# A change to a kernel

A Trainium2 kernel in raw Bass. Each change is traced through the code before it is run; then its result is given, and at the end why.

## The inputs

From the reference program:

~~~python
kernel_name = 'mk_seq_postln_d1_jaxref_r8_9eb48a'
~~~

The reference program's inputs, by name, type and shape:

~~~text
L0_attn_hidden_states: float32 [16, 256, 256]
L0_attn_qkv_w: float32 [6144, 256]
L0_attn_out_w: float32 [256, 2048]
L0_attn_gate_w: float32 [2048, 256]
L0_attn_norm_w: float32 [2048]
L0_ffn_gate_w: float32 [256, 64]
L0_ffn_bias: float32 [64]
L0_ffn_w_gate: float32 [64, 256, 96]
L0_ffn_w_up: float32 [64, 256, 96]
L0_ffn_w_down: float32 [64, 96, 256]
L0_ffn_ws_gate: float32 [256, 96]
L0_ffn_ws_up: float32 [256, 96]
L0_ffn_ws_down: float32 [96, 256]
~~~

## The kernel

This version passes the check below. Parts that the changes do not touch are left out, as marked.

~~~python
import concourse.bass as bass
from concourse import mybir
from contextlib import ExitStack
F32 = mybir.dt.float32
F16 = mybir.dt.float16
U32 = mybir.dt.uint32
ALU = mybir.AluOpType
ACT = mybir.ActivationFunctionType
P = 128
SEQS, T, HID = 16, 256, 256
TOK = SEQS * T
HEADS, HD = 32, 64
INNER = HEADS * HD
QH = 4
NQ = HEADS // QH
STEPS = SEQS * NQ
NT = T // P
NC = HID // P
QW, GW, OW = NC * 3 * 256, NC * 256, 2 * HID
PREP = QW + GW + OW
W_SCALE = 1024.0
EPS = 1e-5
EXP, TOPK, GROUPS, TOPG, FF = 64, 6, 8, 4, 96
CAP = 2 * ((2 * 128) * TOPK // EXP)
ROUTE_SCALE = 2.5
# ... lines 26 to 38 stand in the diff
def wait_apart(eng, passed, *waits):
    for sem, v in waits:
        wait(eng, sem, v)
    eng.sem_inc(passed, 1)
class Chain:
    def __init__(self, eng, sem, before, passed=None):
        self.eng, self.sem, self.before, self.n, self.passed = eng, sem, before, 0, passed
    def link(self, instruction):
        self.n += 1
        instruction.then_inc(self.sem, 1)
        if self.passed is None:
            self.eng.wait_ge(self.sem, self.before + self.n)
# ... lines 51 to 63 stand in the diff
        def sem(name):
            return ctx.enter_context(nc.semaphore(name))
        W = sb("W", [P, 2 * NQ * (QW + GW)], F16)
        Wv = W[:, :].rearrange("p (s q n) -> p s q n", s=2, q=NQ)
        Wo = sb("Wo", [P, 2, NQ, OW], F16)
        stage = sb("stage", [P, 2, PREP])
        D = sb("D", [P, NQ, QH * T])
        nw = sb("nw", [P, HEADS // 2])
        xs = sb("xs", [P, NC * T])
        xh = sb("xh", [P, 2 * NC * T], F16)
        xl = sb("xl", [P, 2 * NC * T], F16)
# ... lines 75 to 83 left out
        S = sb("S", [P, QH, T + P])
# ... lines 85 to 87 left out
        sq = sb("sq", [P, 2 * T])
        acc = sb("acc", [P, 2 * T])
        o32 = sb("o32", [P, NT, HID])
        z = sb("z", [P, NT, HID])
# ... lines 92 to 98 stand in the diff
        nmr = sb("nmr", [P, 2, FIN])
        frs = sb("frs", [P, 2, FIN])
        fmv = sb("fmv", [P, 2, FIN, 2])
        xr = sb("xr", [P, NT, ROW])
        x1T = sb("x1T", [P, NC, T])
        wr = sb("wr", [P, NC, EXP])
        wsh = sb("wsh", [P, NC, 2 * FF])
        wsd = sb("wsd", [FF, HID])
        b2 = sb("b2", [P, NT, EXP])
        ident = sb("ident", [P, P])
        triu = sb("triu", [P, T], F16)
        triu32 = sb("triu32", [P, T])
# ... lines 111 to 129 left out
        cumb = sb("cumb", [EXP, T + CAP])
        carry = sb("carry", [EXP, 1])
        vals = sb("vals", [EXP, CAP])
        found = sb("found", [EXP, CAP], U32)
# ... lines 134 to 153 stand in the diff
        W32 = W[:, :].bitcast(F32)
        ring = [W32[:, r * PAIR_W:(r + 1) * PAIR_W] for r in range(RING)]
# ... lines 156 to 163 stand in the diff
        pT, pH, pDn = [pQ, pG], [pK, pS0], [pV, pS1]
        s_dve_passed, s_pool_passed = sem("s_dve_passed"), sem("s_pool_passed")
# ... lines 166 to 176 stand in the diff
        s_xn = sem("s_xn")
        s_q, s_k, s_v, s_g = sem("s_q"), sem("s_k"), sem("s_v"), sem("s_g")
        s_qe, s_ke, s_ve, s_ge = sem("s_qe"), sem("s_ke"), sem("s_ve"), sem("s_ge")
        s_ql = sem("s_ql")
        s_q2 = sem("s_q2")
        s_k2 = sem("s_k2")
        s_S = sem("s_S")
# ... lines 184 to 206 left out
        s_zero = sem("s_zero")
        s_ids, s_idp, s_idx = sem("s_ids"), sem("s_idp"), sem("s_idx")
        s_slots = sem("s_slots")
        s_gcol = sem("s_gcol")
        s_ring = [sem(f"s_ring{i}") for i in range(RING)]
        s_gath = [sem(f"s_gath{i}") for i in range(4)]
# ... lines 213 to 221 stand in the diff
        def has(g):
            return not isinstance(g, int) or 0 <= g < STEPS
        def sequences(eng, step):
            for q in range(NQ):
# ... lines 226 to 231 left out
        def behind(b):
            return not (isinstance(b, int) and b == 0)
        @block.sync
# ... lines 235 to 260 stand in the diff
                    ahead = (b + 1) % SEQS
                    sp.dma_start(xs[:, :].rearrange("p (c n) -> p c n", c=NC),
                                 xT_t[bass.ds(ahead, 1)].rearrange("o p c n -> (o p) c n")).then_inc(s_xin, 16)
                sp.wait_ge(s_z, b)
                sp.dma_start(xn[:, :, :], x_t[bass.ds(b - 1, 1)].rearrange("o p t n -> (o p) t n")).then_inc(s_xn, 16)
                sp.wait_ge(s_bs, b + 1)
                sp.dma_start(base_t[bass.ds(b - 1, 1)].rearrange("o p t n -> (o p) t n"), bs[:, :, :]).then_inc(s_base, 16)
                sp.wait_ge(s_w, b)
                sp.dma_start(rows_t[bass.ds(b - 1, 1)].rearrange("o p t n -> (o p) t n"), xr[:, :, :]).then_inc(s_rows, 16)
            with sp.Fori(1, SEQS) as b:
                sequence(b)
            def load_pair(p, r):
                one = bass.ds(p, 1)
                sp.dma_start(ring[r][:, 0:4 * NC * FF], w_experts[one].rearrange("o p n -> (o p) n")).then_inc(s_ring[r], 16)
                sp.dma_start(ring[r][0:FF, 4 * NC * FF:PAIR_W], w_down[one].rearrange("o p n -> (o p) n")).then_inc(s_ring[r], 16)
            sp.wait_ge(s_g, STEPS)
            for r in range(RING):
                load_pair(r, r)
            sequence(SEQS)
            with sp.Fori(1, PAIRS // RING) as i:
# ... lines 281 to 300 stand in the diff
                for i, (a, m) in enumerate(terms):
                    last = nc.tensor.matmul(dst, a, m, start=(i == 0), stop=(i == len(terms) - 1), **kw)
                return last
            PASSES = [(0, 0), (1, 0), (0, 1)]
            def tokens(b, part, c, t0, n):
                at = (b % 2) * (NC * T) + (c * T + t0)
                return (xh, xl)[part][:, bass.ds(at, n)]
            def weights(part, q, col, n):
                return Wv[:, part, q, col:col + n]
            def transposed(b, q, bank, cols):
                for u in range(2):
                    last = group(bank[:, u * T:(u + 1) * T],
# ... lines 313 to 338 stand in the diff
                    pe.wait_ge(s_k2, h + 1)
                    wait(pe, s_Sm, 2 * h)
                else:
# ... lines 342 to 349 left out
            def attention(q, h):
                pe.wait_ge(s_Sm, 2 * h + 2)
                pe.wait_ge(s_ve, h + 1)
                wait(pe, s_sq, h)
# ... lines 354 to 363 left out
            def output(b, q, h):
                pe.wait_ge(s_yl, h + 1)
                if q == 0:
                    wait(pe, s_oe, b)
# ... lines 368 to 375 left out
            def piece(b, q, h):
                if q in (1, 2, 3, 4, 5, 6):
                    wait(pe, s_sq, h)
# ... lines 379 to 407 left out
                if q == 6:
# ... lines 409 to 411 left out
                    nc.tensor.matmul(pC[0:EXP, P:T], mask[:, 1, :], triu[:, 0:P], start=False, stop=True).then_inc(s_cum, 1)
            def bank_of_attention(b, q):
                if behind(b) and q == 6:
                    pe.wait_ge(s_bs, b + 1)
                elif behind(b) and q >= 2:
# ... lines 417 to 422 stand in the diff
                if has(g):
                    project_q(b, q, g)
                    project_k(b, q, g)
# ... lines 426 to 433 left out
                if has(g - 2):
                    output(b, (q - 2) % NQ, g - 2)
                if has(g - 1):
# ... lines 437 to 448 stand in the diff
                for c in range(NC):
                    last = nc.tensor.transpose(pT[r % 2][:, c * P:c * P + BANDS], xg[:, r, c * P:(c + 1) * P],
                                               ident[0:BANDS, 0:BANDS])
                last.then_inc(s_mT, 1)
            def gate_up(p, r):
                pe.wait_ge(s_xgT, p + 1)
                pe.wait_ge(s_ring[r], 32 * (p // 4 + 1) if isinstance(p, int) else p * 8 + (32 - 8 * r))
                wait(pe, s_mh, p - 1)
# ... lines 457 to 461 left out
            def down(p, r):
                pe.wait_ge(s_mh, p + 1)
                wait(pe, s_wo, p - 1)
# ... lines 465 to 480 left out
            pairs(PAIRS // RING - 1)
            down(PAIRS - 1, RING - 1)
        @block.scalar
# ... lines 484 to 491 stand in the diff
                                                ACT.Copy, scale=nw[:, 2 * Q + u:2 * Q + u + 1])
                last.then_inc(s_wh, 1)
            def act_q(q, g):
                act.wait_ge(s_q, g + 1)
                wait(act, s_q2, g)
                wait(act, s_S, 2 * (g - 1))
                nc.scalar.activation(q32[:, :, :], pQ[:, :].rearrange("p (u n) -> p u n", u=2), ACT.Silu, scale=1 / W_SCALE)
                for e, (a, z_) in enumerate(HALF):
                    src = pQ[a:z_, :].rearrange("p (u n) -> p u n", u=2)
# ... lines 501 to 503 left out
            def act_k(q, g):
                act.wait_ge(s_k, g + 1)
                wait(act, s_k2, g)
# ... lines 507 to 510 left out
                nc.scalar.activation(khB[64:128, :, :], b_, ACT.Silu, scale=1 / W_SCALE).then_inc(s_ke, 1)
            def act_v(q, g):
                act.wait_ge(s_v, g + 1)
                wait(act, s_C, g - 1)
                nc.scalar.activation(v32[q % 2][:, :, :].rearrange("p t n -> p (t n)"), pV[:, :], ACT.Silu,
                                     scale=1 / W_SCALE).then_inc(s_ve, 1)
            def act_gate(q, g):
                act.wait_ge(s_g, g + 1)
                wait(act, s_y, g - 1)
                nc.scalar.activation(gt[q % 2][:, :], pG[:, :], ACT.Tanh, scale=0.5 / W_SCALE).then_inc(s_ge, 1)
            def act_y(h):
                act.wait_ge(s_y, h + 1)
                wait(act, s_D, h)
                nc.scalar.activation(yh[:, :], y32[:, :], ACT.Copy).then_inc(s_yh, 1)
                wait(act, s_acc, h)
                nc.scalar.activation(sq[:, :], pC[:, :], ACT.Square).then_inc(s_sq, 1)
            def piece(b, q):
                if q == 3:
                    act.wait_ge(s_T, b)
                    nc.scalar.activation(x1T[:, :, :].rearrange("p c n -> p (c n)"), pC[:, :], ACT.Copy).then_inc(s_x1T, 1)
                if q == 4:
                    act.wait_ge(s_r, b)
                    nc.scalar.activation(th[:, :, :].rearrange("p t n -> p (t n)"), pC[:, 0:NT * EXP], ACT.Tanh,
                                         scale=0.5).then_inc(s_th, 1)
                if q == 5:
                    act.wait_ge(s_gu, b)
                    nc.scalar.activation(hs[:, :], pC[0:FF, 0:T], ACT.Silu).then_inc(s_hs, 1)
            def step(b, q):
# ... lines 539 to 555 stand in the diff
                act.wait_ge(s_mT, p + 1)
                wait(act, s_mgu, p - 1)
                nc.scalar.activation(xgT[:, r % 2, :, :],
                                     pT[r % 2][:, 0:NC * P].rearrange("p (c n) -> p c n", c=NC)[:, :, 0:BANDS],
                                     ACT.Copy).then_inc(s_xgT, 1)
            def pairs(i):
                for r in range(RING):
# ... lines 563 to 566 left out
                    wait(act, s_mh, p - 1)
                    nc.scalar.activation(mhs[:, r % 2, :], pH[r % 2][0:FF, 0:2 * CAP], ACT.Silu).then_inc(s_mhs, 1)
            evacuate(0, 0)
            pairs(0)
# ... lines 571 to 589 stand in the diff
                    last = nc.vector.scalar_tensor_tensor(Wo[:, 1, Q, cols], stage[:, i, a:a + HID],
                                                          nw[:, 2 * Q + u:2 * Q + u + 1], Wo[:, 0, Q, cols],
                                                          ALU.mult, ALU.subtract)
                last.then_inc(s_wl, 1)
            def gate(q, h):
                dve.wait_ge(s_C, h + 1)
                dve.wait_ge(s_ge, h + 1)
                nc.vector.scalar_tensor_tensor(y32[:, :], gt[q % 2][:, :], 1.0, pC[:, :], ALU.add, ALU.mult).then_inc(s_y, 1)
            def low_y(h):
                dve.wait_ge(s_yh, h + 1)
                nc.vector.tensor_tensor(yl[:, :], y32[:, :], yh[:, :], ALU.subtract).then_inc(s_yl, 1)
            def low_q(q, g):
# ... lines 602 to 604 left out
                nc.vector.tensor_tensor(l[64:128, :, 1, :], q32[64:128, :, :], h[64:128, :, 1, :], ALU.subtract).then_inc(s_ql, 1)
# ... lines 606 to 608 left out
            def low_k(q, g):
                dve.wait_ge(s_ke, g + 1)
                k = k2[q % 2]
                nc.vector.tensor_tensor(k[64:128, :, 0, :], k32[0:64, :, :], k[0:64, :, 0, :], ALU.subtract)
                nc.vector.tensor_tensor(k[64:128, :, 1, :], k32[64:128, :, :], khB[64:128, :, :], ALU.subtract).then_inc(s_k2, 1)
# ... lines 614 to 620 stand in the diff
                                        d[:, :, 0:P], ALU.mult).then_inc(s_Sm, 1)
            def norm_sums(b):
                f = (2 * W_SCALE) ** 2
                dve.wait_ge(s_ss, b)
                nc.vector.tensor_scalar(ssv[:, :], pC[:, 0:NT], f / INNER, f * EPS, ALU.mult, ALU.add).then_inc(s_sse, 1)
            def residual(b):
                chain = Chain(dve, s_ln1, LN1_LINKS * (b - 1), s_dve_passed)
                dve.wait_ge(s_oe, b)
                dve.wait_ge(s_rstd1, b)
                dve.wait_ge(s_xn, 16 * b)
                for t in range(NT):
                    last = nc.vector.scalar_tensor_tensor(z[:, t, :], o32[:, t, :], rstd1[:, t:t + 1], xn[:, t, :], ALU.mult, ALU.add)
# ... lines 633 to 642 stand in the diff
                nc.vector.tensor_copy(ssv[:, :], vv[:, 0:NT]).then_inc(s_var, 1)
                assert chain.n == LN1_LINKS
            def normed(b):
# ... lines 646 to 652 left out
            def route_scores(b):
                chain = route["chain"] = Chain(dve, s_route, ROUTE_LINKS * (b - 1), s_dve_passed)
# ... lines 655 to 661 left out
            def route_groups(b):
                chain = route["chain"]
# ... lines 664 to 673 left out
            def route_experts(b):
                chain = route["chain"]
# ... lines 676 to 686 left out
            def route_weights(b):
                chain = route["chain"]
# ... lines 689 to 699 left out
            def evacuate_output(b):
                dve.wait_ge(s_D, 8 * b)
                nc.vector.tensor_copy(o32[:, :, :].rearrange("p t n -> p (t n)"), pO[:, :]).then_inc(s_oe, 1)
            def add_shared(b):
                dve.wait_ge(s_dn, b)
                dve.wait_ge(s_base, 16 * b)
                nc.vector.tensor_tensor(bs[:, :, :], pC[:, :].rearrange("p (t n) -> p t n", t=NT), xr[:, :, 0:HID],
                                        ALU.add).then_inc(s_bs, 1)
            def running_counts(b):
                dve.wait_ge(s_cum, b)
                nc.vector.tensor_scalar(cumb[:, 0:T], pC[0:EXP, 0:T], carry[:, 0:1], None, ALU.add).then_inc(s_cume, 1)
# ... lines 711 to 714 left out
            def fill_slots(b):
                chain = Chain(dve, s_find, FIND_LINKS * (b - 1), s_dve_passed)
                chain.link(nc.vector.tensor_copy(carry[:, :], cumb[:, T - 1:T]))
# ... lines 718 to 728 stand in the diff
                        evacuate_output(b)
                        residual(b)
                    if q == 4:
                        route_scores(b)
                    if q == 5:
                        dve.wait_ge(s_hs, b)
                        nc.vector.tensor_tensor(hT[:, :], hs[:, :], pC[0:FF, T:2 * T], ALU.mult).then_inc(s_h, 1)
# ... lines 736 to 752 left out
                if has(g - 1):
                    decayed(b, (q - 1) % NQ, g - 1, 0)
                if has(g):
# ... lines 756 to 761 stand in the diff
            nc.vector.memset(zeros[:, :], 0.0).then_inc(s_init, 1)
# ... lines 763 to 796 stand in the diff
                for r in range(RING):
                    p = RING * i + r
                    dve.wait_ge(s_mhs, p + 1)
# ... lines 800 to 806 stand in the diff
                        gather_column(p + 3, (r + 3) % 4)
            for p in range(3):
                gather_column(p, p)
            pairs(0)
            with dve.Fori(1, PAIRS // RING - 1) as i:
# ... lines 812 to 837 stand in the diff
                at = (b % 2) * (NC * T)
                waits = [(s_xin, 16 * (b + 1))]
                if not (isinstance(b, int) and b < 2):
                    waits.append((s_g, NQ * (b - 1)))
                wait_apart(pool, s_pool_passed, *waits)
                nc.gpsimd.tensor_copy(xh[:, bass.ds(at, NC * T)], xs[:, :]).then_inc(s_xh, 1)
                pool.wait_ge(s_xh, b + 1)
                nc.gpsimd.tensor_tensor(xl[:, bass.ds(at, NC * T)], xs[:, :], xh[:, bass.ds(at, NC * T)], ALU.subtract).then_inc(s_x, 1)
            def add_squares(b, q, h):
                if q == 0:
                    wait_apart(pool, s_pool_passed, (s_sq, h + 1), (s_ss, b))
                    nc.gpsimd.tensor_copy(acc[:, :], sq[:, :]).then_inc(s_acc, 1)
                else:
                    pool.wait_ge(s_sq, h + 1)
                    pool.wait_ge(s_acc, h)
                    nc.gpsimd.tensor_tensor(acc[:, :], acc[:, :], sq[:, :], ALU.add).then_inc(s_acc, 1)
            def step(b, q):
                g = b * NQ + q
                last_b = isinstance(b, int) and b == SEQS
                if behind(b) and q == 2:
# ... lines 858 to 860 left out
                    nc.gpsimd.tensor_tensor(rstd2[:, 0:NT], vv[:, 0:NT], mhalf[:, 0:NT], ALU.pow).then_inc(s_rstd2, 1)
                if has(g - 2):
                    add_squares(b, (q - 2) % NQ, g - 2)
                if q == 3 and not last_b:
# ... lines 865 to 872 stand in the diff
                nc.gpsimd.indirect_dma_start(xg[:, r, :], None, grows[:, :],
                                             bass.IndirectOffsetOnAxis(ap=gcol[:, r:r + 1], axis=0)).then_inc(s_gath[r], 16)
            def pairs(i):
                for r in range(RING):
# ... lines 877 to 886 stand in the diff
            pool.wait_ge(s_base, 16 * (SEQS + 1))
            pool.wait_ge(s_zero, 16)
            pairs(0)
# ... lines 890 to 896 stand in the diff
    import numpy as np
    import concourse.bacc as bacc
# ... lines 899 to 905 stand in the diff
    slope = (slope * np.float32(1.0 - 0 / (32 - 1 + 1e-05) + 1e-05)).astype(np.float32)
    dist = np.arange(T)[None, :] - np.arange(P)[:, None]
    decay = np.where(dist >= 0, np.exp(-slope.astype(np.float64)[:, None, None] * np.maximum(dist, 0)), 0.0).astype(np.float32)
# ... lines 909 to 916 stand in the diff
        "x": x,
        "xT": x.T,
        "wprep": np.concatenate([qkv, gate, wout], axis=2),
# ... lines 920 to 923 left out
        "w_router": by_chunk(a["L0_ffn_gate_w"]),
        "bias2": np.broadcast_to(a["L0_ffn_bias"][None, None, :], (P, NT, EXP)),
        "w_shared": by_chunk(np.concatenate([a["L0_ffn_ws_gate"], a["L0_ffn_ws_up"]], axis=1)),
# ... lines 927 to 933 stand in the diff
    aps = {k: nc.dram_tensor(k, v.shape, mybir.dt.from_np(v.dtype), kind="ExternalInput").ap() for k, v in arrays.items()}
    out = nc.dram_tensor("out", (TOK, HID), F32, kind="ExternalOutput").ap()
    block_kernel(nc, **aps, out=out)
    r = run_bass_kernel_spmd(nc, [arrays], core_ids=[0])
    return r.results[0]["out"].reshape(SEQS, T, HID)
~~~

## The check

Each version is built for the chip and then run in the instruction-level simulator with its race detector on. The run must end, and the outputs must be finite and agree with the reference within bounds. A version can fail by a data race, a semaphore race, a deadlock, NaN or inf, wrong values, a read of memory that it has not written, or a refusal by the build. The simulator fills memory that was never written with NaN and refuses most reads of bytes that still belong to an earlier tile.

## Change 1, to the kernel above

~~~diff
--- before.py
+++ after.py
@@ -26,13 +26,23 @@
 PAIRS = EXP // 2
 ROW = HID + EXP
 BANDS = 112
-DUMMY = 64
+BAND = 64
 NEG = -1e30
 FAR = 8192.0
 RING = 4
 PAIR_W = 2 * 2 * NC * FF + 2 * HID
 FIN = 4
-LN1_LINKS, ROUTE_LINKS, FIND_LINKS, FIN_LINKS = 3, 14, 5, 3
+FINALS = TOK // P // FIN
+LN1_LINKS, ROUTE_LINKS, FIND_LINKS = 3, 14, 5
+PARTS = 4
+PART = NC * 256
+EARLY = 2
+def parts_split(quad, part):
+    steps = PARTS + 1 if quad < EARLY else 2
+    before = quad * (PARTS + 1) if quad < EARLY else EARLY * (PARTS + 1) + (quad - EARLY) * 2
+    return before + (part + 1 if quad < EARLY else (1 if part < PARTS else steps))
+def split_ranges(quad):
+    return [(i * PART, (i + 1) * PART) for i in range(PARTS)] if quad < EARLY else [(0, PARTS * PART)]
 def wait(eng, sem, value):
     if not (isinstance(value, int) and value <= 0):
         eng.wait_ge(sem, value)
@@ -51,13 +61,13 @@
         else:
             wait_apart(self.eng, self.passed, (self.sem, self.before + self.n))
 def block_kernel(nc, x, xT, wprep, normw, decay, eye, tri, w_router, bias2, w_shared, w_shared_down,
-                 w_experts, w_down, pair_pick, out):
+                 w_experts, w_down, slot_consts, out):
     grows = nc.dram_tensor("gather_rows", (TOK, ROW), F32, kind="Internal").ap()
-    sums = [nc.dram_tensor(f"sums{i}", (TOK + DUMMY, HID), F32, kind="Internal").ap() for i in range(2)]
+    sums = nc.dram_tensor("sums", (2 * TOK + P, HID), F32, kind="Internal").ap()
     x_t = x.rearrange("(b t p) n -> b p t n", t=NT, p=P)
     xT_t = xT.rearrange("(c p) (b n) -> b p c n", p=P, b=SEQS)
     rows_t = grows.rearrange("(b t p) n -> b p t n", t=NT, p=P)
-    base_t = sums[0][0:TOK, :].rearrange("(b t p) n -> b p t n", t=NT, p=P)
+    base_t = sums[0:TOK, :].rearrange("(b t p) n -> b p t n", t=NT, p=P)
     with ExitStack() as ctx:
         def sb(name, shape, dt=F32):
             return ctx.enter_context(nc.sbuf_tensor(f"sb_{name}", shape, dt))
@@ -92,7 +102,7 @@
         ssv = sb("ssv", [P, NT])
         rstd1 = sb("rstd1", [P, NT])
         mhalf = sb("mhalf", [P, FIN])
-        st6 = sb("st6", [P, FIN, 6])
+        st6 = sb("st6", [P, 2, FIN, 6])
         mv = sb("mv", [P, FIN, 2])
         vv = sb("vv", [P, FIN])
         rstd2 = sb("rstd2", [P, FIN])
@@ -134,20 +144,23 @@
         foundf = sb("foundf", [EXP, CAP])
         pen = sb("pen", [EXP, CAP])
         cand = sb("cand", [EXP, CAP])
-        ids = sb("ids", [EXP, CAP])
-        idsg = sb("idsg", [EXP, CAP])
+        ids = sb("ids", [EXP, BAND])
+        idsg = sb("idsg", [EXP, BAND])
+        idss = sb("idss", [EXP, BAND])
         first = sb("first", [EXP, 1])
-        dummy = sb("dummy", [EXP, CAP])
-        pick = sb("pick", [EXP, 2 + PAIRS])
+        slotc = sb("slotc", [EXP, 3 + PAIRS + BAND])
+        pick, pairof, region, dummy = (slotc[:, 0:2], slotc[:, 2:2 + PAIRS], slotc[:, 2 + PAIRS:3 + PAIRS],
+                                       slotc[:, 3 + PAIRS:3 + PAIRS + BAND])
+        bandg = sb("bandg", [EXP, BANDS])
         bands = sb("bands", [EXP, BANDS])
         gidx = sb("gidx", [BANDS, PAIRS], U32)
-        sidx = sb("sidx", [CAP, EXP], U32)
+        sidx = sb("sidx", [BANDS, PAIRS], U32)
         gcol = sb("gcol", [BANDS, 4], U32)
-        scol = sb("scol", [CAP, 4, 2], U32)
-        zeros = sb("zeros", [P, 512])
+        scol = sb("scol", [BANDS, 4], U32)
+        zeros = sb("zeros", [P, HID])
         flat = stage[:, :, :].rearrange("p s n -> p (s n)")
         xg = flat[0:BANDS, 0:4 * ROW].rearrange("p (s n) -> p s n", s=4)
-        wo = flat[0:CAP, 1280:2304].rearrange("p (s e n) -> p s e n", s=2, e=2)
+        wo = flat[0:BANDS, 1280:1792].rearrange("p (s n) -> p s n", s=2)
         xgT = flat[:, 2304:2752].rearrange("p (s c n) -> p s c n", s=2, c=NC)
         mhs = flat[0:FF, 2752:2944].rearrange("p (s n) -> p s n", s=2)
         mh = flat[0:FF, 2944:3136].rearrange("p (s n) -> p s n", s=2)
@@ -156,8 +169,10 @@
         ring_gu = [s[:, 0:4 * NC * FF].rearrange("p (e g c f) -> p e g c f", e=2, g=2, c=NC) for s in ring]
         ring_d = [s[0:FF, 4 * NC * FF:PAIR_W].rearrange("p (e n) -> p e n", e=2) for s in ring]
         D1 = D[:, :, :].rearrange("p q n -> p (q n)")
-        f0 = [D1[:, r * 1024:(r + 1) * 1024].rearrange("p (k n) -> p k n", k=FIN) for r in range(4)]
-        f1 = [D1[:, (4 + r) * 1024:(5 + r) * 1024].rearrange("p (k n) -> p k n", k=FIN) for r in range(4)]
+        CHUNK = FIN * HID
+        f0 = [D1[:, c * CHUNK:(c + 1) * CHUNK].rearrange("p (k n) -> p k n", k=FIN) for c in range(FINALS)]
+        behind_ring = W32[:, RING * PAIR_W:RING * PAIR_W + FINALS * CHUNK]
+        f1 = [behind_ring[:, c * CHUNK:(c + 1) * CHUNK].rearrange("p (k n) -> p k n", k=FIN) for c in range(FINALS)]
         pQ, pK, pV, pG, pS0, pS1, pC, pO = [
             ctx.enter_context(nc.psum_tensor(n, [P, 512], F32))
             for n in ("pQ", "pK", "pV", "pG", "pS0", "pS1", "pC", "pO")]
@@ -166,11 +181,12 @@
         s_const = sem("s_const")
         s_init = sem("s_init")
         s_tri = sem("s_tri")
-        s_nw = sem("s_nw")
+        s_nwin, s_nw = sem("s_nwin"), sem("s_nw")
         s_mhalf = sem("s_mhalf")
+        s_part = [sem(f"s_part{i}") for i in range(PARTS)]
         s_stage = [sem(f"s_stage{i}") for i in range(2)]
-        s_wh = sem("s_wh")
-        s_wl = sem("s_wl")
+        s_decay = [sem(f"s_decay{i}") for i in range(2)]
+        s_wh, s_wl = sem("s_wh"), sem("s_wl")
         s_xin = sem("s_xin")
         s_xh = sem("s_xh")
         s_x = sem("s_x")
@@ -213,9 +229,9 @@
         s_mT, s_xgT = sem("s_mT"), sem("s_xgT")
         s_mgu, s_mhs, s_mh = sem("s_mgu"), sem("s_mhs"), sem("s_mh")
         s_md, s_wo = sem("s_md"), sem("s_wo")
-        s_sc = [sem(f"s_sc{i}") for i in range(2)]
-        s_fl = [sem(f"s_fl{i}") for i in range(4)]
-        s_fin = sem("s_fin")
+        s_sc = sem("s_sc")
+        s_fl = [sem(f"s_fl{i}") for i in range(FINALS)]
+        s_fadd, s_fst, s_fag = sem("s_fadd"), sem("s_fst"), sem("s_fag")
         s_fv, s_frs, s_nm, s_fo, s_out = sem("s_fv"), sem("s_frs"), sem("s_nm"), sem("s_fo"), sem("s_out")
         block = ctx.enter_context(nc.Block())
         HALF = [(0, 64), (64, 128)]
@@ -235,26 +251,32 @@
         def _(sp):
             def load_weights(Q):
                 if Q >= 2:
-                    sp.wait_ge(s_wl, Q - 1)
+                    sp.wait_ge(s_wl, parts_split(Q - 2, PARTS))
                 sp.dma_start(stage[:, Q % 2, :], wprep[Q]).then_inc(s_stage[Q % 2], 16)
-                sp.dma_start(D[:, Q, :], decay[Q]).then_inc(s_stage[Q % 2], 16)
+            def load_decays(Q):
+                sp.dma_start(D[:, Q, :], decay[Q]).then_inc(s_decay[Q % 2], 16)
             sp.dma_start(xs[:, :].rearrange("p (c n) -> p c n", c=NC), xT_t[0]).then_inc(s_xin, 16)
-            sp.dma_start(nw[:, :], normw).then_inc(s_const, 16)
-            load_weights(0)
+            for i in range(PARTS):
+                sp.dma_start(stage[:, 0, i * PART:(i + 1) * PART], wprep[0][:, i * PART:(i + 1) * PART]).then_inc(s_part[i], 16)
+            sp.dma_start(nw[:, :], normw).then_inc(s_nwin, 16)
+            sp.dma_start(stage[:, 0, PARTS * PART:PREP], wprep[0][:, PARTS * PART:PREP]).then_inc(s_stage[0], 16)
             load_weights(1)
+            load_decays(0)
+            load_decays(1)
             small = [(ident[:, :], eye), (triu32[:, :], tri), (wr[:, :, :], w_router), (b2[:, :, :], bias2),
-                     (wsh[:, :, :], w_shared), (wsd[:, :], w_shared_down), (pick[:, :], pair_pick)]
+                     (wsh[:, :, :], w_shared), (wsd[:, :], w_shared_down), (slotc[:, :], slot_consts)]
             for dst, src in small:
                 sp.dma_start(dst, src).then_inc(s_const, 16)
             sp.wait_ge(s_x, 1)
             sp.dma_start(xs[:, :].rearrange("p (c n) -> p c n", c=NC), xT_t[1]).then_inc(s_xin, 16)
             for Q in range(2, NQ):
                 load_weights(Q)
+                load_decays(Q)
             sp.wait_ge(s_init, 1)
-            sp.dma_start(sums[1][0:TOK, :].rearrange("(p k) n -> p (k n)", p=P).rearrange("p (r m) -> p r m", m=512),
-                         zeros[:, :].unsqueeze(1).broadcast_to([P, TOK * HID // P // 512, 512])).then_inc(s_zero, 16)
+            sp.dma_start(sums[TOK:2 * TOK, :].rearrange("(p k) n -> p (k n)", p=P).rearrange("p (r m) -> p r m", m=HID),
+                         zeros[:, :].unsqueeze(1).broadcast_to([P, TOK // P, HID])).then_inc(s_zero, 16)
             for i, opened in enumerate((s_rows, s_base)):
-                sp.dma_start(sums[i][TOK:TOK + DUMMY, :], zeros[0:DUMMY, 0:HID]).then_inc(opened, 16)
+                sp.dma_start(sums[2 * TOK + BAND * i:2 * TOK + BAND * (i + 1), :], zeros[0:BAND, 0:HID]).then_inc(opened, 16)
             def sequence(b):
                 if not (isinstance(b, int) and b == SEQS):
                     sp.wait_ge(s_x, b + 1)
@@ -281,20 +303,15 @@
                 for r in range(RING):
                     sp.wait_ge(s_md, RING * (i - 1) + r + 1)
                     load_pair(RING * i + r, r)
-            parts = [a[0:TOK, :].rearrange("(p c k) n -> c p k n", p=P, k=FIN) for a in (*sums, out)]
-            for i in range(2):
-                sp.wait_ge(s_sc[i], 16 * PAIRS)
-            chunks = TOK // P // FIN
-            for c in range(chunks + 3):
-                if c < chunks:
-                    if c >= 4:
-                        sp.wait_ge(s_out, 16 * (c - 3))
-                    sp.dma_start(f0[c % 4], parts[0][c]).then_inc(s_fl[c % 4], 16)
-                    sp.dma_start(f1[c % 4], parts[1][c]).then_inc(s_fl[c % 4], 16)
-                if c >= 3:
-                    sp.wait_ge(s_fo, c - 2)
-                    sp.dma_start(parts[2][c - 3], f1[(c - 3) % 4]).then_inc(s_out, 16)
-            sp.wait_ge(s_out, 16 * chunks)
+            parts = [a.rearrange("(p c k) n -> c p k n", p=P, k=FIN) for a in (sums[0:TOK, :], sums[TOK:2 * TOK, :], out)]
+            sp.wait_ge(s_sc, 16 * PAIRS)
+            for c in range(FINALS):
+                sp.dma_start(f0[c], parts[0][c]).then_inc(s_fl[c], 16)
+                sp.dma_start(f1[c], parts[1][c]).then_inc(s_fl[c], 16)
+            for c in range(FINALS):
+                sp.wait_ge(s_fo, c + 1)
+                sp.dma_start(parts[2][c], f1[c]).then_inc(s_out, 16)
+            sp.wait_ge(s_out, 16 * FINALS)
         @block.tensor
         def _(pe):
             def group(dst, terms, **kw):
@@ -313,26 +330,31 @@
                                  [(weights(w, q, cols(c) + u * P, P), tokens(b, t, c, 0, T))
                                   for c in range(NC) for w, t in PASSES])
                 return last
+            def weights_split(b, q, part):
+                if isinstance(b, int) and b == 0:
+                    pe.wait_ge(s_wl, parts_split(q, part))
             def project_q(b, q, g):
-                if isinstance(b, int):
-                    pe.wait_ge(s_wl, q + 1)
+                weights_split(b, q, 0)
                 if q == 0:
                     pe.wait_ge(s_x, b + 1)
                 wait(pe, s_qe, g)
-                transposed(b, q, pQ, lambda c: c * 768).then_inc(s_q, 1)
+                transposed(b, q, pQ, lambda c: c * 256).then_inc(s_q, 1)
             def project_k(b, q, g):
+                weights_split(b, q, 1)
                 wait(pe, s_ke, g)
-                transposed(b, q, pK, lambda c: c * 768 + 256).then_inc(s_k, 1)
+                transposed(b, q, pK, lambda c: PART + c * 256).then_inc(s_k, 1)
             def project_v(b, q, g):
+                weights_split(b, q, 2)
                 wait(pe, s_ve, g)
                 for t in range(NT):
                     last = group(pV[:, t * T:(t + 1) * T],
-                                 [(tokens(b, tk, c, t * P, P), weights(w, q, c * 768 + 512, QH * HD))
+                                 [(tokens(b, tk, c, t * P, P), weights(w, q, 2 * PART + c * 256, QH * HD))
                                   for c in range(NC) for w, tk in PASSES])
                 last.then_inc(s_v, 1)
             def project_gate(b, q, g):
+                weights_split(b, q, 3)
                 wait(pe, s_ge, g)
-                transposed(b, q, pG, lambda c: QW + c * 256).then_inc(s_g, 1)
+                transposed(b, q, pG, lambda c: 3 * PART + c * 256).then_inc(s_g, 1)
             def scores(q, h, u):
                 if u == 0:
                     pe.wait_ge(s_q2, h + 1)
@@ -417,6 +439,9 @@
                     pe.wait_ge({2: s_sse, 3: s_x1T, 4: s_th, 5: s_h, 7: s_cume}[q], b)
             def step(b, q):
                 g = b * NQ + q
+                if isinstance(b, int) and b == 0 and q == 2:
+                    pe.wait_ge(s_const, 16 * 7)
+                    pe.wait_ge(s_tri, 1)
                 if isinstance(b, int) and b == SEQS and q >= 2:
                     piece(b, q, STEPS)
                     return
@@ -437,12 +462,11 @@
                     scores((q - 1) % NQ, g - 1, 1)
                 if behind(b):
                     piece(b, q, g - 1)
-            pe.wait_ge(s_const, 16 * 8)
-            pe.wait_ge(s_tri, 1)
             sequences(pe, step)
             pe.wait_ge(s_ids, 1)
-            nc.tensor.matmul(pC[0:BANDS, 0:PAIRS], bands[:, :], pick[:, 2:2 + PAIRS], start=True, stop=True)
-            nc.tensor.matmul(pO[0:CAP, 0:EXP], ids[:, :], ident[0:EXP, 0:EXP], start=True, stop=True).then_inc(s_idp, 1)
+            for dst, a in ((pC, bandg), (pO, bands)):
+                last = nc.tensor.matmul(dst[0:BANDS, 0:PAIRS], a[:, :], pairof, start=True, stop=True)
+            last.then_inc(s_idp, 1)
             def transpose_rows(p, r):
                 pe.wait_ge(s_gath[r], 16 * (p // 4 + 1) if isinstance(p, int) else p * 4 + (16 - 4 * r))
                 wait(pe, s_xgT, p - 1)
@@ -484,8 +508,15 @@
         def _(act):
             def split_weights(Q):
                 i = Q % 2
-                act.wait_ge(s_stage[i], 32 * (Q // 2 + 1))
-                nc.scalar.activation(Wv[:, 0, Q, :], stage[:, i, 0:QW + GW], ACT.Copy, scale=W_SCALE)
+                if Q > 0:
+                    act.wait_ge(s_stage[i], 16 * (Q // 2 + 1))
+                for n, (a, z_) in enumerate(split_ranges(Q)):
+                    if Q == 0:
+                        act.wait_ge(s_part[n], 16)
+                    nc.scalar.activation(Wv[:, 0, Q, a:z_], stage[:, i, a:z_], ACT.Copy, scale=W_SCALE).then_inc(s_wh, 1)
+                if Q == 0:
+                    act.wait_ge(s_stage[i], 16)
+                    act.wait_ge(s_nw, 1)
                 for u in range(2):
                     a = QW + GW + u * HID
                     last = nc.scalar.activation(Wo[:, 0, Q, u * HID:(u + 1) * HID], stage[:, i, a:a + HID],
@@ -539,17 +570,21 @@
                 g = b * NQ + q
                 if behind(b):
                     piece(b, q)
-                if isinstance(b, int) and b == 0 and q + 1 < NQ:
+                first = isinstance(b, int) and b == 0
+                if first and 0 < q < NQ - 1:
                     split_weights(q + 1)
                 if has(g):
                     act_q(q, g)
+                if first and q == 0:
+                    split_weights(1)
                 if has(g - 2):
                     act_y(g - 2)
                 if has(g):
                     act_k(q, g)
                     act_v(q, g)
                     act_gate(q, g)
-            act.wait_ge(s_nw, 1)
+            act.wait_ge(s_xin, 16)
+            nc.scalar.activation(xh[:, 0:NC * T], xs[:, :], ACT.Copy).then_inc(s_xh, 1)
             split_weights(0)
             sequences(act, step)
             def evacuate(p, r):
@@ -571,19 +606,21 @@
             with act.Fori(1, PAIRS // RING - 1) as i:
                 pairs(i)
             pairs(PAIRS // RING - 1)
-            for c in range(TOK // P // FIN):
+            for c in range(FINALS):
                 act.wait_ge(s_nm, c + 1)
                 for k in range(FIN):
-                    last = nc.scalar.activation(f1[c % 4][:, k, :], f0[c % 4][:, k, :], ACT.Identity,
+                    last = nc.scalar.activation(f1[c][:, k, :], f0[c][:, k, :], ACT.Identity,
                                                 scale=frs[:, c % 2, k:k + 1], bias=nmr[:, c % 2, k:k + 1])
                 last.then_inc(s_fo, 1)
         @block.vector
         def _(dve):
             def split_weights(Q):
                 i = Q % 2
-                dve.wait_ge(s_wh, Q + 1)
-                nc.vector.scalar_tensor_tensor(Wv[:, 1, Q, :], stage[:, i, 0:QW + GW], W_SCALE, Wv[:, 0, Q, :],
-                                               ALU.mult, ALU.subtract)
+                for n, (a, z_) in enumerate(split_ranges(Q)):
+                    dve.wait_ge(s_wh, parts_split(Q, n))
+                    nc.vector.scalar_tensor_tensor(Wv[:, 1, Q, a:z_], stage[:, i, a:z_], W_SCALE, Wv[:, 0, Q, a:z_],
+                                                   ALU.mult, ALU.subtract).then_inc(s_wl, 1)
+                dve.wait_ge(s_wh, parts_split(Q, PARTS))
                 for u in range(2):
                     a = QW + GW + u * HID
                     cols = slice(u * HID, (u + 1) * HID)
@@ -614,7 +651,7 @@
             def decayed(b, q, h, u):
                 dve.wait_ge(s_S, 2 * h + u + 1)
                 if isinstance(b, int) and u == 0 and b == 0:
-                    dve.wait_ge(s_stage[q % 2], 32 * (q // 2 + 1))
+                    dve.wait_ge(s_decay[q % 2], 16 * (q // 2 + 1))
                 d = D[:, q, :].rearrange("p (h n) -> p h n", h=QH)[:, 2 * u:2 * u + 2, :]
                 nc.vector.tensor_tensor(S[:, 2 * u:2 * u + 2, 0:T], pS0[:, :].rearrange("p (h n) -> p h n", h=2), d, ALU.mult)
                 nc.vector.tensor_tensor(S[:, 2 * u:2 * u + 2, T:T + P], pS1[:, 0:2 * P].rearrange("p (h n) -> p h n", h=2),
@@ -633,10 +670,10 @@
                 last.then_inc(s_z, 1)
                 dve.wait_ge(s_z, b + 1)
                 for t in range(NT):
-                    last = nc.vector.bn_stats(st6[:, t, :], z[:, t, :])
+                    last = nc.vector.bn_stats(st6[:, 0, t, :], z[:, t, :])
                 chain.link(last)
                 for t in range(NT):
-                    last = nc.vector.bn_aggr(mv[:, t, :], st6[:, t, :])
+                    last = nc.vector.bn_aggr(mv[:, t, :], st6[:, 0, t, :])
                 chain.link(last)
                 last = nc.vector.tensor_scalar(vv[:, 0:NT], mv[:, 0:NT, 1], EPS, None, ALU.add)
                 chain.link(last)
@@ -718,11 +755,16 @@
                 chain.link(nc.vector.tensor_copy(foundf[:, :], found[:, :]))
                 chain.link(nc.vector.tensor_scalar(pen[:, :], foundf[:, :], float(T), FAR, ALU.is_ge, ALU.mult))
                 chain.link(nc.vector.scalar_tensor_tensor(cand[:, :], foundf[:, :], first[:, 0:1], pen[:, :], ALU.add, ALU.add))
-                nc.vector.tensor_tensor(ids[:, :], ids[:, :], cand[:, :], ALU.min)
+                nc.vector.tensor_tensor(ids[:, 0:CAP], ids[:, 0:CAP], cand[:, :], ALU.min)
                 chain.link(nc.vector.tensor_scalar(first[:, :], first[:, :], float(T), None, ALU.add))
                 assert chain.n == FIND_LINKS, chain.n
             def step(b, q):
                 g = b * NQ + q
+                if isinstance(b, int) and b == 0 and q == 1:
+                    dve.wait_ge(s_const, 16 * 7)
+                    nc.vector.tensor_copy(triu[:, :], triu32[:, :]).then_inc(s_tri, 1)
+                    dve.wait_ge(s_mhalf, 2)
+                    nc.vector.tensor_copy(cumb[:, T:T + CAP], vals[:, :])
                 if behind(b):
                     if q == 2:
                         norm_sums(b)
@@ -756,6 +798,8 @@
                     low_k(q, g)
                 if has(g - 1):
                     decayed(b, (q - 1) % NQ, g - 1, 1)
+                if isinstance(b, int) and b == SEQS and q == 1:
+                    nc.vector.memset(flat[0:BANDS, 1280:1792], 0.0)
                 if behind(b) and q == 7:
                     fill_slots(b)
                     route_weights(b)
@@ -763,34 +807,33 @@
             nc.vector.memset(z[:, :, :], 0.0).then_inc(s_z, 1)
             nc.vector.memset(bs[:, :, :], 0.0).then_inc(s_bs, 1)
             for a, value in ((ones[:, :], 1.0), (gs[:, :, :], NEG), (carry[:, :], 0.0), (first[:, :], 0.0),
-                             (bands[:, :], 0.0), (ids[:, :], 4 * FAR)):
+                             (ids[:, :], 4 * FAR)):
                 nc.vector.memset(a, value)
-            dve.wait_ge(s_const, 16 * 8)
+            dve.wait_ge(s_xh, 1)
+            nc.vector.tensor_tensor(xl[:, 0:NC * T], xs[:, :], xh[:, 0:NC * T], ALU.subtract).then_inc(s_x, 1)
+            dve.wait_ge(s_nwin, 16)
             nc.vector.tensor_scalar(nw[:, :], nw[:, :], W_SCALE, None, ALU.mult).then_inc(s_nw, 1)
-            nc.vector.tensor_copy(triu[:, :], triu32[:, :]).then_inc(s_tri, 1)
-            dve.wait_ge(s_mhalf, 3)
-            nc.vector.tensor_copy(cumb[:, T:T + CAP], vals[:, :])
             split_weights(0)
             sequences(dve, step)
             chain = Chain(dve, s_slots, 0)
-            chain.link(nc.vector.tensor_tensor(ids[:, :], ids[:, :], dummy[:, :], ALU.min))
+            nc.vector.scalar_tensor_tensor(idss[:, :], ids[:, :], region, dummy, ALU.add, ALU.min)
             chain.link(nc.vector.tensor_scalar(idsg[:, :], ids[:, :], float(TOK - 1), None, ALU.min))
-            for e in range(2):
-                last = nc.vector.tensor_scalar(bands[:, 64 * e:64 * e + CAP], idsg[:, :], pick[:, e:e + 1], None, ALU.mult)
+            for dst, src in ((bandg, idsg), (bands, idss)):
+                for e, (a, z_) in enumerate(((0, BAND), (BAND, BANDS))):
+                    last = nc.vector.tensor_scalar(dst[:, a:z_], src[:, 0:z_ - a], pick[:, e:e + 1], None, ALU.mult)
             last.then_inc(s_ids, 1)
             dve.wait_ge(s_idp, 1)
             nc.vector.tensor_copy(gidx[:, :], pC[0:BANDS, 0:PAIRS])
-            nc.vector.tensor_copy(sidx[:, :], pO[0:CAP, 0:EXP]).then_inc(s_idx, 1)
+            nc.vector.tensor_copy(sidx[:, :], pO[0:BANDS, 0:PAIRS]).then_inc(s_idx, 1)
             dve.wait_ge(s_idx, 1)
             def gather_column(p, r):
                 nc.vector.tensor_copy(gcol[:, r:r + 1], gidx[:, bass.ds(p, 1)]).then_inc(s_gcol, 1)
             def weigh(p, r):
                 dve.wait_ge(s_md, p + 1)
+                wait(dve, s_sc, 16 * (p - 1))
                 for e in range(2):
-                    wait(dve, s_sc[e], 16 * (p - 1))
-                for e in range(2):
-                    a = 64 * e
-                    last = nc.vector.tensor_scalar(wo[:, r % 2, e, :], pDn[r % 2][a:a + CAP, 0:HID],
+                    a = BAND * e
+                    last = nc.vector.tensor_scalar(wo[a:a + CAP, r % 2, :], pDn[r % 2][a:a + CAP, 0:HID],
                                                    xg[a:a + CAP, r, bass.ds(2 * p + (HID + e), 1)], None, ALU.mult)
                 last.then_inc(s_wo, 1)
             def pairs(i):
@@ -800,7 +843,7 @@
                     wait(dve, s_md, p - 1)
                     nc.vector.tensor_tensor(mh[:, r % 2, :], mhs[:, r % 2, :], pH[r % 2][0:FF, 2 * CAP:4 * CAP],
                                             ALU.mult).then_inc(s_mh, 1)
-                    nc.vector.tensor_copy(scol[:, r, :], sidx[:, bass.ds(2 * p, 2)])
+                    nc.vector.tensor_copy(scol[:, r:r + 1], sidx[:, bass.ds(p, 1)])
                     if not (isinstance(p, int) and p == 0):
                         weigh(p - 1, (r - 1) % RING)
                     if not (isinstance(p, int) and p + 3 >= PAIRS):
@@ -812,26 +855,31 @@
                 pairs(i)
             pairs(PAIRS // RING - 1)
             weigh(PAIRS - 1, RING - 1)
-            chunks = TOK // P // FIN
-            chain = Chain(dve, s_fin, 0)
-            for c in range(chunks + 1):
-                if c < chunks:
-                    dve.wait_ge(s_fl[c % 4], 32 * (c // 4 + 1))
+            for c in range(FINALS + 2):
+                if c < FINALS:
+                    dve.wait_ge(s_fl[c], 32)
+                    nc.vector.tensor_tensor(f0[c], f0[c], f1[c], ALU.add).then_inc(s_fadd, 1)
+                if 1 <= c <= FINALS:
+                    dve.wait_ge(s_fst, c)
+                    if c >= 3:
+                        dve.wait_ge(s_fo, c - 2)
+                    for k in range(FIN):
+                        last = nc.vector.bn_aggr(fmv[:, (c - 1) % 2, k, :], st6[:, (c - 1) % 2, k, :])
+                    last.then_inc(s_fag, 1)
+                if c < FINALS:
+                    dve.wait_ge(s_fadd, c + 1)
+                    for k in range(FIN):
+                        last = nc.vector.bn_stats(st6[:, c % 2, k, :], f0[c][:, k, :])
+                    last.then_inc(s_fst, 1)
+                if 1 <= c <= FINALS:
+                    dve.wait_ge(s_fag, c)
                     if c >= 2:
-                        dve.wait_ge(s_fo, c - 1)
-                    chain.link(nc.vector.tensor_tensor(f0[c % 4], f0[c % 4], f1[c % 4], ALU.add))
-                    for k in range(FIN):
-                        last = nc.vector.bn_stats(st6[:, k, :], f0[c % 4][:, k, :])
-                    chain.link(last)
-                    for k in range(FIN):
-                        last = nc.vector.bn_aggr(fmv[:, c % 2, k, :], st6[:, k, :])
-                    chain.link(last)
-                if c >= 1:
-                    dve.wait_ge(s_frs, c)
-                    nc.vector.scalar_tensor_tensor(nmr[:, (c - 1) % 2, :], fmv[:, (c - 1) % 2, :, 0], -1.0, frs[:, (c - 1) % 2, :],
+                        dve.wait_ge(s_frs, c - 1)
+                    nc.vector.tensor_scalar(vv[:, :], fmv[:, (c - 1) % 2, :, 1], EPS, None, ALU.add).then_inc(s_fv, 1)
+                if c >= 2:
+                    dve.wait_ge(s_frs, c - 1)
+                    nc.vector.scalar_tensor_tensor(nmr[:, c % 2, :], fmv[:, c % 2, :, 0], -1.0, frs[:, c % 2, :],
                                                    ALU.mult, ALU.mult).then_inc(s_nm, 1)
-                if c < chunks:
-                    nc.vector.tensor_scalar(vv[:, :], fmv[:, c % 2, :, 1], EPS, None, ALU.add).then_inc(s_fv, 1)
         @block.gpsimd
         def _(pool):
             def split_tokens(b):
@@ -865,8 +913,6 @@
                     split_tokens(b + 1)
             nc.gpsimd.memset(mhalf[:, :], -0.5).then_inc(s_mhalf, 1)
             nc.gpsimd.iota(vals[:, :], [[1, CAP]], base=1, channel_multiplier=0, allow_small_or_imprecise_dtypes=True).then_inc(s_mhalf, 1)
-            nc.gpsimd.iota(dummy[:, :], [[1, CAP]], base=TOK, channel_multiplier=0, allow_small_or_imprecise_dtypes=True).then_inc(s_mhalf, 1)
-            split_tokens(0)
             sequences(pool, step)
             def gather(p, r):
                 wait_apart(pool, s_pool_passed, (s_gcol, p + 1), (s_wo, p - 3))
@@ -877,10 +923,9 @@
                     p = RING * i + r
                     if not (isinstance(p, int) and p + 3 >= PAIRS):
                         gather(p + 3, (r + 3) % 4)
-                    for e in range(2):
-                        wait_apart(pool, s_pool_passed, (s_wo, p + 1), (s_sc[e], 16 * p))
-                        nc.gpsimd.indirect_dma_start(sums[e][:, :], bass.IndirectOffsetOnAxis(ap=scol[:, r, e:e + 1], axis=0),
-                                                     wo[:, r % 2, e, :], None, compute_op=ALU.add).then_inc(s_sc[e], 16)
+                    wait_apart(pool, s_pool_passed, (s_wo, p + 1), (s_sc, 16 * p))
+                    nc.gpsimd.indirect_dma_start(sums[:, :], bass.IndirectOffsetOnAxis(ap=scol[:, r:r + 1], axis=0),
+                                                 wo[:, r % 2, :], None, compute_op=ALU.add).then_inc(s_sc, 16)
             pool.wait_ge(s_rows, 16 * (SEQS + 1))
             for p in range(3):
                 gather(p, p)
@@ -890,7 +935,7 @@
             with pool.Fori(1, PAIRS // RING - 1) as i:
                 pairs(i)
             pairs(PAIRS // RING - 1)
-            for c in range(TOK // P // FIN):
+            for c in range(FINALS):
                 pool.wait_ge(s_fv, c + 1)
                 nc.gpsimd.tensor_tensor(frs[:, c % 2, :], vv[:, :], mhalf[:, :], ALU.pow).then_inc(s_frs, 1)
 def kernel(**inputs):
@@ -899,7 +944,7 @@
     from concourse.bass_utils import run_bass_kernel_spmd
     a = {k: np.asarray(v) for k, v in inputs.items()}
     x = np.ascontiguousarray(a["L0_attn_hidden_states"]).reshape(TOK, HID)
-    qkv = a["L0_attn_qkv_w"].reshape(NQ, QH, 3, HD, NC, P).transpose(0, 5, 4, 2, 1, 3).reshape(NQ, P, QW)
+    qkv = a["L0_attn_qkv_w"].reshape(NQ, QH, 3, HD, NC, P).transpose(0, 5, 2, 4, 1, 3).reshape(NQ, P, QW)
     gate = a["L0_attn_gate_w"].reshape(NQ, QH * HD, NC, P).transpose(0, 3, 2, 1).reshape(NQ, P, GW)
     wout = a["L0_attn_out_w"].reshape(HID, NQ, 2, P).transpose(1, 3, 2, 0).reshape(NQ, P, OW)
     slope = ((1.0 / 2.0 ** (8.0 / HEADS)) ** (np.arange(HEADS, dtype=np.float32) + np.float32(1.0))).astype(np.float32)
@@ -909,8 +954,9 @@
     decay = decay.reshape(NQ, QH, P, T).transpose(0, 2, 1, 3).reshape(NQ, P, QH * T)
     tri = np.concatenate([np.triu(np.ones((P, P), np.float32)), np.ones((P, T - P), np.float32)], axis=1)
     e = np.arange(EXP)
-    pair_pick = np.concatenate([(e[:, None] % 2 == np.arange(2)[None, :]),
-                                (e[:, None] // 2 == np.arange(PAIRS)[None, :])], axis=1).astype(np.float32)
+    slot_consts = np.concatenate([e[:, None] % 2 == np.arange(2)[None, :], e[:, None] // 2 == np.arange(PAIRS)[None, :],
+                                  TOK * (e[:, None] % 2), 2 * TOK + BAND * (e[:, None] % 2) + np.arange(BAND)[None, :]],
+                                 axis=1).astype(np.float32)
     by_chunk = lambda w: w.reshape(NC, P, -1).transpose(1, 0, 2)
     gu = np.stack([a["L0_ffn_w_gate"], a["L0_ffn_w_up"]], axis=1).reshape(PAIRS, 2, 2, NC, P, FF)
     arrays = {
@@ -927,7 +973,7 @@
         "w_shared_down": a["L0_ffn_ws_down"],
         "w_experts": gu.transpose(0, 4, 1, 2, 3, 5).reshape(PAIRS, P, 4 * NC * FF),
         "w_down": a["L0_ffn_w_down"].reshape(PAIRS, 2, FF, HID).transpose(0, 2, 1, 3).reshape(PAIRS, FF, 2 * HID),
-        "pair_pick": pair_pick,
+        "slot_consts": slot_consts,
     }
     arrays = {k: np.ascontiguousarray(v) for k, v in arrays.items()}
     nc = bacc.Bacc("TRN2", target_bir_lowering=False, num_devices=1)
~~~

### Trace

1. The diff, in its order.
- Constants: BAND=64, FINALS=8, PART=512, `parts_split`, `split_ranges`. FIN_LINKS goes.
- DRAM: `sums` becomes one tensor of 8320 rows.
- SBUF: `st6` doubled. New `idss`, `slotc`, `bandg`. `sidx`, `scol` and `wo` go to 112 partitions, `zeros` to 256 columns. `f0`/`f1` get 8 slots each.
- Semaphores: `s_nwin`, `s_part[4]`, `s_decay[2]`, one `s_sc`, `s_fl[8]`, `s_fadd`, `s_fst`, `s_fag`.
- SP: weight load 0 is cut into parts, decay loads get their own semaphores, finals load without slot reuse.
- PE: waits per part, new column layout, const wait moved to q=2, two index matmuls.
- ACT: partial splits, `xh` for b=0, `split_weights(1)` after `act_q`.
- DVE: `xl` for b=0, partial splits, slot arithmetic, memset of `wo`, final loop re-pipelined.
- Pool: one scatter per pair, no `split_tokens(0)`.
- Host: qkv transpose, `slot_consts`.

2. Do the split counts agree? ACT increments `s_wh` 4+1 times for Q=0 and Q=1, then 1+1 for each later Q. `parts_split(0,0..4)` is 1..5, Q=1 gives 6..10, Q=2 gives 11 and 12, Q=7 gives 21 and 22. DVE increments `s_wl` in the same pattern. `split_ranges` ends at 2048 = QW+GW. The counts agree.

3. Is the new layout right? The transpose (0,5,2,4,1,3) gives columns `j*512 + c*256 + head*64 + hd`. PE reads q at `c * 256`, k at `PART + c * 256`, v at `2 * PART + c * 256`, gate at `3 * PART` = 1536 = QW. Each matches.

4. Does PE read `Wo` of quad 7 before its low half lands? PE waits at most for 21, while `Wo` completes at 22. `output` first runs `pe.wait_ge(s_yl, h + 1)`, here 8, and DVE issues `low_y(7)` after split 7, since it depends on projections made from that split. The skill's VectorE queue is strict FIFO, so this is covered.

5. Tokens of b=0. ACT waits `s_xin` 16, writes `xh`, `s_xh`=1. DVE waits for that, writes `xl`, `s_x`=1. SP reloads `xs` only after `s_x`≥1, so both readers are finished. Pool's `split_tokens(1)` waits `s_xin` 32, then makes `s_xh`=2. The increments of both semaphores are ordered.

6. `nw` and constants. DVE waits `s_nwin` 16, scales `nw`, increments `s_nw`, and ACT waits for that before `Wo`. `small` has 7 loads, and the waits are for 16*7, the total. `s_tri` comes from DVE's q=1 and PE waits at q=2, with no cycle. `s_mhalf` has two increments left and the wait is 2.

7. Decay loads. SP issues `load_decays(0)` and `load_decays(1)`, later `load_weights(Q)` and then `load_decays(Q)` for Q=2..7. Each does `.then_inc(s_decay[Q % 2], 16)`, so decays 0, 2, 4 and 6 share `s_decay[0]`. DVE waits `dve.wait_ge(s_decay[q % 2], 16 * (q // 2 + 1))`, 16 for q=0. Question: must decay 0 have landed before decay 2 is issued? SP's waits between them are `s_x`≥1 and `s_wl`≥5.

8. What stands behind `s_wl`≥5: DVE's split of quad 0, which needs `s_wh` 5. That needs `s_part[0..3]`, `s_stage[0]`≥16 and `s_nw`. None carries a decay increment. Before the change, ACT waited `s_stage[i]` at `32 * (Q // 2 + 1)`, and that 32 included the decay DMA, so the next use of the semaphore was ordered. Removing decay from that count removed the order.

9. Could DVE itself close it? The only printed wait on `s_decay` is in `decayed`, which for quad 0 runs at step q=1 after `s_S`. Scores of quad 0 require projections that require `s_wl`≥1..4, and the fifth `s_wl` comes from the end of the same `split_weights(0)`, called before `sequences(dve, step)`. So SP can pass `s_wl`≥5 before DVE reaches the wait for decay 0.

10. Decay 0 (512 KiB) and decay 2 can therefore be in flight together on one semaphore. The DMA page of the Trainium skill says that engines finish independently and that a wait can be filled by a later DMA's early completions when two in-flight DMAs share a semaphore. It also says that the issuing queue gives no completion order. By the count of `s_decay[0]` alone, the wait for 16 could be met by increments of decay 2 while part of `D[:, 0, :]` is unwritten. The middle trip is alike: for Q=4 SP waits `s_wl` 12, which involves `s_stage[0]` 32 and no decay 2 completion. Decays 1, 3, 5 and 7 have the same gap. The neighbouring loads, split into `s_part[i]` one per DMA, do not have it.

11. Slot indices. `idss` = min(ids + region, dummy). A real id below 4096 becomes at most 8191, below dummy 8192. An unfilled slot is at least 8448, so dummy wins (at most 8319). Rows are unique within a scatter: even expert in region 0, odd in region 1, padding in distinct dummy rows. `slotc` is 2+32+1+64 = 99 columns, as on the host. `bands` and `bandg` are written over all 112 columns.

12. Padding rows 48..63 of `wo`: who writes them? The memset of `flat[0:BANDS, 1280:1792]` at b=SEQS, q=1. The weight splits are long over by then, and `weigh` follows on the same engine behind DVE's wait for `s_idp`, which PE raises only after `s_ids`, an increment that DVE makes after the memset. `weigh(p)` waits `s_sc` 16*(p-1), which frees slot p%2. The scatters are serial by `s_sc` 16*p.

13. Finals. `f0` takes 8192 columns of D. `f1` ends at 5120+8192 = 13312 of 16384. c=0: add, stats. c=1: aggregate 0, stats 1, `s_fv`=1. c=2: waits `s_frs` 1, `s_nm`=1. c=3: waits `s_fo` 1 before reusing slot 0. c=8: waits `s_fo` 6, reachable since `s_nm`=6 was set at c=7. c=9: waits `s_frs` 8, `s_nm`=8. It ends without a cycle, and `vv` is rewritten only after `s_frs` c-1.

14. Zero fill: 32 repeats of 256 columns over 128 partitions cover 4096 rows. The two dummy blocks cover 8192..8319. Pool waits `s_zero`, `s_rows` and `s_base` before the first scatter.

15. Weighing. Arithmetic, layout, space and the final loop close. The remaining fault is the shared `s_decay` pair: two unordered DMAs can meet one wait, first at DVE's wait for 16 in step b=0, q=1. A stale read of `D` would be its consequence, so the semaphore race ranks first. The doubt left is whether the detector treats DMAs of one issuing queue as ordered. The forecast is a semaphore race.

Verdict before the run: it fails with a semaphore race (chance of passing: 27 in 100).

### Result

The version failed with a data race.

~~~text
RaceCondition: Single-core race (core 0)
READ(sb_D) without proper synchronization with prior op WRITE(sb_D) that updates s_decay1 to 64, but this READ only waited on s_decay1 >= 48. The prior op is SDMA packets on HWDGE queue of SP (qSPDynamicHW) engines 0,1,2,3,4,5,6,7,8,9,10,11,12,13,14,15 (#29 on engine 0).
Prior Instruction I-88 :  SP DMACopy out=[dt.float32@sb_D_set+7168:[[8192, 128], [1, 1024]]] in=[dt.float32@decay_set+917504:[[1024, 128], [1, 1024]]] queue=qSPDynamicHW mode=Copy oob_is_err=True cce_op=AluOpType.bypass single_packet=False ant_dge_precooked=True  update:S[s_decay1]+=16
Current Instruction I-3157 : DVE TensorTensor wait:S[s_S]>=R[DVE_tmp_3154] out=[dt.float32@sb_S_set:[[1536, 128], [384, 2], [1, 256]]] in=[dt.float32@pS0_set:[[512, 128], [1, 512]], dt.float32@sb_D_set+7168:[[8192, 128], [1, 512]]] op=AluOpType.mult 
~~~

## Trying a fix

The DMA named writes `D` from column 7168, so it is decay 7 and brings `s_decay1` to 64. The DVE read of that block follows no wait above 48, which is quad 5's. `decayed` waits only when `b == 0`, but each step handles quad q-1: quad 6 is read in step b=0, q=7, and quad 7 first in step b=1, q=0, inside the loop, hence the register in its `s_S` wait. Formerly ACT's `s_stage` wait for 128 covered decay 7; moving decays to `s_decay` removed that cover. DVE needs a wait for 64 before the loop; beside quad 6's wait it runs once. Steps 7 to 10 pursued something else, the shared counts: by the count of `s_decay` alone a later decay could fill an earlier wait. On that reading SP must therefore await decay Q-2 before issuing decay Q.

~~~diff
--- before.py
+++ after.py
@@ -255,4 +255,6 @@
                 sp.dma_start(stage[:, Q % 2, :], wprep[Q]).then_inc(s_stage[Q % 2], 16)
             def load_decays(Q):
+                if Q >= 2:
+                    sp.wait_ge(s_decay[Q % 2], 16 * (Q // 2))
                 sp.dma_start(D[:, Q, :], decay[Q]).then_inc(s_decay[Q % 2], 16)
             sp.dma_start(xs[:, :].rearrange("p (c n) -> p c n", c=NC), xT_t[0]).then_inc(s_xin, 16)
@@ -653,4 +655,6 @@
                 if isinstance(b, int) and u == 0 and b == 0:
                     dve.wait_ge(s_decay[q % 2], 16 * (q // 2 + 1))
+                    if q == NQ - 2:
+                        dve.wait_ge(s_decay[(NQ - 1) % 2], 16 * (NQ // 2))
                 d = D[:, q, :].rearrange("p (h n) -> p h n", h=QH)[:, 2 * u:2 * u + 2, :]
                 nc.vector.tensor_tensor(S[:, 2 * u:2 * u + 2, 0:T], pS0[:, :].rearrange("p (h n) -> p h n", h=2), d, ALU.mult)
~~~

DVE now passes `s_decay[1]` at 64, the total of its four loads, before any read of quad 7. SP's waits for 16, 32 and 48 put each later load's increments after the earlier load's. Neither adds a cycle: decay loads depend on earlier splits, never on `decayed`. No semaphore or memory is added. The remaining risk is a fault hidden behind this one, in the single scatter or the finals, though both close on paper. Chance of passing: 82 in 100.

The patched version passed the check.

The run confirms that the kernel passes with both hunks together; no chip run was made. DVE's wait for 64 cures the read of quad 7; SP's waits only order the shared counts. They give up overlap: decay Q, and the SP loads queued after it, wait for decay Q-2, and quad 6 waits for decay 7. The forecast's "never on `decayed`" is false: ACT's later splits follow `act_y`, whose `s_y` needs `s_Sm`. Only earlier quads are involved, so no cycle arises. The try's "SP must therefore await decay Q-2" is too strict: issuing decay Q only after DVE's wait for decay Q-2, or giving each decay load its own semaphore, would order the shared counts too.

## Why change 1 failed

By the DMA page of the Trainium skill, only the full completion count shows that data landed, and the issuing queue gives no completion order. Before the change DVE knew that decay 7 had landed from ACT's combined count, through `s_wh`. The body of `sequences` and DVE's calls of its later splits are left out: that quad 7 is first read inside the loop is borne out by the register in the message, while the old cover through `s_wh` assumes that DVE's split 7 comes before that read. On a chip the read of quad 7 could also meet stale `D`, though the load is issued well ahead; not run.

The trace in hindsight. Step 9 called the line in `decayed` "The only printed wait on `s_decay`" and never asked for which quads it runs. Step 7 evaluated it for q=0 alone, and no later step ran it to quad 7. Running the last trip, with `(q - 1) % NQ` at q=0 giving quad 7 when b=1, against the guard `b == 0` would have shown a read with no wait.

Step 8 rightly saw that ACT's old count of 32 included the decay DMA, but pursued only the sharing of `s_decay`. The checker reported no fault for that sharing in the failing version. SP's added waits in the patched version order those loads. Step 15's sentence "The remaining fault is the shared `s_decay` pair" was false: the fault was the read of quad 7 with no wait.

To carry over. When a load is moved off a semaphore that another engine's wait counted, list every first read of that load's buffer and run the remaining guarded wait to the last index, above all where a software-pipelined step reads the last slice in the next outer iteration.
